# A change to a kernel

A Trainium2 kernel in Tile for eight cores. Each change is traced through the code before it is run; then its result is given, and at the end why.

## The inputs

From the reference program:

~~~python
kernel_name = 'mk_xattn_ffn_d1_seqx_r4_bb3742'
~~~

The reference program's inputs, by name, type and shape, before any split over the cores:

~~~text
x: bfloat16 [4, 512, 512]
ctx_512: bfloat16 [4, 512, 128]
L0_xattn_W0: bfloat16 [8, 128, 64]
L0_xattn_a_self0: bfloat16 [8, 64]
L0_xattn_a_neigh0: bfloat16 [8, 64]
L0_xattn_b0: bfloat16 [8, 64]
L0_xattn_W1: bfloat16 [8, 512, 64]
L0_xattn_a_self1: bfloat16 [8, 64]
L0_xattn_a_neigh1: bfloat16 [8, 64]
L0_xattn_b1: bfloat16 [8, 64]
L0_ffn_gate_w: bfloat16 [16, 512]
L0_ffn_expert_up_w: bfloat16 [16, 704, 512]
L0_ffn_expert_down_w: bfloat16 [16, 512, 352]
L0_ffn_shared_up_w: bfloat16 [1408, 512]
L0_ffn_shared_down_w: bfloat16 [512, 704]
~~~

## The kernel

This version passes the check below.

~~~python
import concourse.bass as bass
import concourse.tile as tile
from concourse import mybir
from concourse.masks import make_identity
from contextlib import ExitStack
from concourse.libnrt import PhysicalAddress, get_dma_mask_from_physical, logical_to_physical_core_id
F32 = mybir.dt.float32
BF = mybir.dt.bfloat16
I32 = mybir.dt.int32
U32 = mybir.dt.uint32
ACT = mybir.ActivationFunctionType
ALU = mybir.AluOpType
AX = mybir.AxisListType
GROUPS = [4, 4, 4, 2, 1, 1]
def input_shard_spec():
    return {
        "x": (("core_a", "core_b"), None, None),
        "ctx_512": (("core_a", "core_b"), None, None),
    }
def kernel(tc, ins, outs):
    nc = tc.nc
    x = ins["x"]
    ctx = ins["ctx_512"]
    out = outs[0]
    V = nc.vector
    S = nc.scalar
    T = nc.tensor
    with ExitStack() as es:
        cpool = es.enter_context(tc.sbuf_pool(name="const", bufs=1))
        wpool = es.enter_context(tc.sbuf_pool(name="wts", bufs=1))
        ppool = es.enter_context(tc.sbuf_pool(name="persist", bufs=1))
        psA = es.enter_context(tc.psum_pool(name="psA", bufs=1))
        acc = [psA.tile([128, 512], F32, name=f"acc{t}") for t in range(2)]
        U = [psA.tile([128, 2, 256], F32, name=f"U{c}") for c in range(3)]
        M = [psA.tile([128, 512], F32, name=f"M{k}") for k in range(3)]
        fp = es.enter_context(tc.sbuf_pool(name="ffn", bufs=2))
        ges = ExitStack()
        gpool = ges.enter_context(tc.sbuf_pool(name="gat", bufs=1))
        tpool = ges.enter_context(tc.sbuf_pool(name="tmp", bufs=2))
        xt = gpool.tile([128, 4, 512], BF, name="xt")
        xv = x[0].rearrange("(t p) d -> p t d", p=128)
        ctxn = gpool.tile([128, 4, 128], BF, name="ctxn")
        w0 = gpool.tile([128, 8, 64], BF, name="w0")
        bb = gpool.tile([1, 2, 512], BF, name="bb")
        gwn = gpool.tile([16, 512], BF, name="gwn")
        w1 = gpool.tile([128, 8, 4, 64], BF, name="w1")
        av = gpool.tile([32, 64], BF, name="av")
        nc.sync.dma_start(out=xt[:, 0, :], in_=xv[:, 0, :])
        nc.sync.dma_start(out=xt[:, 1, :], in_=xv[:, 1, :])
        nc.sync.dma_start(out=xt[:, 2:4, :], in_=xv[:, 2:4, :])
        nc.scalar.dma_start(out=ctxn[:], in_=ctx[0].rearrange("(c p) f -> p c f", p=128))
        nc.sync.dma_start(out=w0[:], in_=ins["L0_xattn_W0"].rearrange("h f o -> f h o"))
        nc.sync.dma_start(out=bb[:, 0], in_=ins["L0_xattn_b0"].rearrange("h o -> (h o)").unsqueeze(0))
        nc.sync.dma_start(out=w1[:], in_=ins["L0_xattn_W1"].rearrange("h (p c) o -> p h c o", c=4))
        nc.sync.dma_start(out=gwn[:], in_=ins["L0_ffn_gate_w"][:, :])
        for l in range(2):
            for k, nm in enumerate(("self", "neigh")):
                nc.sync.dma_start(out=av[16 * l + 8 * k:16 * l + 8 * k + 8, :], in_=ins[f"L0_xattn_a_{nm}{l}"][:, :])
        nc.sync.dma_start(out=bb[:, 1], in_=ins["L0_xattn_b1"].rearrange("h o -> (h o)").unsqueeze(0))
        pid = nc.sync.partition_id()
        pid2 = nc.partition_id(engines=[mybir.EngineType.SP, mybir.EngineType.Activation])
        offs = (pid % 2) * 256
        xo = ppool.tile([128, 2, 512], BF, name="xo")
        nc.sync.dma_start(out=xo[:], in_=x[0, bass.ds(offs, 256), :].rearrange("(t p) d -> p t d", p=128))
        su = wpool.tile([128, 4, 1408], BF, name="su")
        sd = wpool.tile([128, 6, 512], BF, name="sd")
        nc.sync.dma_start_transpose(out=su[:], in_=ins["L0_ffn_shared_up_w"][:, :])
        for i in range(2):
            nc.sync.dma_start_transpose(out=sd[:, 3 * i:3 * i + 2, :], in_=ins["L0_ffn_shared_down_w"][:, 352 * i:352 * i + 256])
            nc.sync.dma_start_transpose(out=sd[:, 3 * i + 2:3 * i + 3, :], in_=ins["L0_ffn_shared_down_w"][:, 352 * i + 224:352 * i + 352])
        eus, eds, where = [], [], []
        uw, dw = ins["L0_ffn_expert_up_w"], ins["L0_ffn_expert_down_w"]
        def load_group(pool, gi):
            e0 = sum(GROUPS[:gi])
            k = GROUPS[gi]
            eu = pool.tile([128, 4, k * 704], BF, name=f"eu{gi}")
            ed = pool.tile([128, 3, k * 512], BF, name=f"ed{gi}")
            nc.sync.dma_start_transpose(out=eu[:], in_=uw[e0:e0 + k].rearrange("e h d -> (e h) d"))
            dv = dw[e0:e0 + k].rearrange("e d h -> (e d) h")
            nc.sync.dma_start_transpose(out=ed[:, 0:2, :], in_=dv[:, 0:256])
            nc.sync.dma_start_transpose(out=ed[:, 2:3, :], in_=dv[:, 224:352])
            eus.append(eu)
            eds.append(ed)
            where.extend((gi, j) for j in range(k))
        for gi in range(2):
            load_group(wpool, gi)
        zz = cpool.tile([128, 512], BF, name="zz")
        nc.gpsimd.memset(zz[:], 0.0)
        ident = cpool.tile([128, 128], BF, name="ident")
        make_identity(nc, ident[:])
        ones = cpool.tile([128, 128], BF, name="ones")
        nc.gpsimd.memset(ones[:], 1.0)
        identf = cpool.tile([128, 128], F32, name="identf")
        nc.gpsimd.tensor_copy(identf[:], ident[:])
        triu = cpool.tile([128, 128], BF, name="triu")
        nc.gpsimd.affine_select(out=triu[:], in_=ones[:], pattern=[[1, 128]], compare_op=ALU.is_gt,
                                fill=0.0, base=0, channel_multiplier=-1)
        iota1 = cpool.tile([128, 256], BF, name="iota1")
        nc.gpsimd.iota(iota1[:], [[1, 256]], base=1, channel_multiplier=0, allow_small_or_imprecise_dtypes=True)
        iota16 = cpool.tile([128, 16], F32, name="iota16")
        nc.gpsimd.iota(iota16[:], [[1, 16]], base=0, channel_multiplier=0, allow_small_or_imprecise_dtypes=True)
        m32 = cpool.tile([128, 1], F32, name="m32")
        nc.gpsimd.memset(m32[:], 1.0)
        nc.gpsimd.memset(m32[0:32], 0.0)
        low = cpool.tile([128, 4, 4], F32, name="low")
        nc.gpsimd.memset(low[:], 1.0)
        nc.gpsimd.affine_select(out=low[:], in_=low[:], pattern=[[1, 4], [-1, 4]], compare_op=ALU.is_gt,
                                fill=0.0, base=0, channel_multiplier=0)
        y = ppool.tile([128, 2, 512], F32, name="y")
        xn = ppool.tile([128, 2, 512], BF, name="xn")
        xnT = ppool.tile([128, 4, 256], BF, name="xnT")
        posm = ppool.tile([128, 2, 16], F32, name="posm")
        cw = ppool.tile([128, 2, 16], F32, name="cw")
        ci = ppool.tile([1, 16], I32, name="ci")
        sgu = [ppool.tile([128, 3, 2, 256], BF, name=f"sgu{k}") for k in range(2)]
        xgs = [ppool.tile([128, 4, 256], BF, name=f"xg{k}") for k in range(2)]
        Ps = [ppool.tile([128, 2, 256], BF, name=f"P{k}") for k in range(2)]
        As = [ppool.tile([128, 3, 256], BF, name=f"a{k}") for k in range(2)]
        PTs = [ppool.tile([128, 2, 256], BF, name=f"PT{k}") for k in range(3)]
        has2 = ppool.tile([128, 16], F32, name="has2")
        yys = [ppool.tile([128, 2, 512], BF, name=f"yy{k}") for k in range(2)]
        onesc = cpool.tile([128, 1], F32, name="onesc")
        nc.gpsimd.memset(onesc[:], 1.0)
        mhalf = cpool.tile([128, 1], F32, name="mhalf")
        nc.gpsimd.memset(mhalf[:], -0.5)
        blk = gpool.tile([128, 2, 128], BF, name="blk")
        nc.gpsimd.memset(blk[:], 0.0)
        nc.gpsimd.memset(blk[0:64, 0, :], 1.0)
        nc.gpsimd.memset(blk[64:128, 1, :], 1.0)
        asel0 = gpool.tile([32, 16], F32, name="asel0")
        nc.gpsimd.memset(asel0[:], 0.0)
        for base in (0, -8):
            nc.gpsimd.affine_select(out=asel0[:].rearrange("p (a l j) -> p a l j", a=2, l=2), in_=asel0[:].rearrange("p (a l j) -> p a l j", a=2, l=2),
                                    pattern=[[-1, 2], [-16, 2], [-2, 4]], compare_op=ALU.not_equal, fill=1.0, base=base, channel_multiplier=1)
        oh = gpool.tile([128, 4, 512], BF, name="oh")
        ohT = gpool.tile([128, 4, 512], BF, name="ohT")
        zT = gpool.tile([128, 512], BF, name="zT")
        h = gpool.tile([128, 4, 4, 128], BF, name="h")
        gT = gpool.tile([128, 4, 256], BF, name="gT")
        gwb = gpool.tile([128, 4, 16], BF, name="gwb")
        mx8 = gpool.tile([128, 4, 8], F32, name="mx8")
        cnt = gpool.tile([128, 4], F32, name="cnt")
        rc = gpool.tile([128, 4], F32, name="rc")
        dg = gpool.tile([128, 4, 128], BF, name="dg")
        rel = [gpool.tile([128, 512], F32, name=f"rel{t}") for t in range(4)]
        e1 = [gpool.tile([128, 512], F32, name=f"e1_{t}") for t in range(2)]
        wsq = gpool.tile([128, 4, 8, 64], BF, name="wsq")
        w0sq = gpool.tile([128, 512], BF, name="w0sq")
        asq = gpool.tile([32, 64], F32, name="asq")
        an = gpool.tile([32, 1], F32, name="an")
        asel = gpool.tile([32, 16], BF, name="asel")
        wx = gpool.tile([128, 8], BF, name="wx")
        aw = gpool.tile([128, 16], F32, name="aw")
        kk = gpool.tile([128, 1], F32, name="kk")
        junk = gpool.tile([128, 512], BF, name="junk")
        junkv = gpool.tile([128, 512], BF, name="junkv")
        xs2 = gpool.tile([128, 4], F32, name="xs2")
        Lc = gpool.tile([128, 16], F32, name="Lc")
        Rc = gpool.tile([128, 16], F32, name="Rc")
        cm = gpool.tile([128, 16], F32, name="cm")
        flf = gpool.tile([1, 1], F32, name="flf")
        flag = gpool.tile([1, 1], I32, name="flag")
        s1 = gpool.tile([128, 2], F32, name="s1")
        nmean = gpool.tile([128, 2], F32, name="nmean")
        var2 = gpool.tile([128, 2], F32, name="var2")
        ve = gpool.tile([128, 2], F32, name="ve")
        rs = gpool.tile([128, 2], F32, name="rs")
        G = nc.gpsimd
        def bank_(x_):
            return x_[:].rearrange("p a b -> p (a b)") if len(x_.shape) == 3 else x_[:]
        def warm(n):
            for _ in range(n):
                T.matmul(acc[1][:], lhsT=zz[:, 0:128], rhs=zz[:], start=True, stop=True)
        def gate(ap):
            T.matmul(acc[1][0:1, 0:1], lhsT=ap, rhs=ap, start=True, stop=True)
        ms_ = tc.manual_schedule(engines={mybir.EngineType.PE, mybir.EngineType.Activation, mybir.EngineType.DVE, mybir.EngineType.Pool})
        es.enter_context(ms_)
        OC = [0, 128, 224]
        def sup_mm(i, c):
            for gu in range(2):
                r0 = 352 * i + OC[c] + 704 * gu
                for d in range(4):
                    T.matmul(U[c][:, gu, :], lhsT=su[:, d, r0:r0 + 128], rhs=xnT[:, d, :], start=(d == 0), stop=(d == 3))
        bB = [U[0], U[1], U[0], U[1]]
        bD = [M[0], M[1], M[2], acc[0]]
        def stAm(t):
            V.max(out=mx8[:, t, :], in_=xt[:, t, :])
        def stA(t):
            V.tensor_scalar(out=oh[:, t, :], in0=xt[:, t, :], scalar1=mx8[:, t, 0:1], scalar2=0.0,
                            op0=ALU.is_equal, op1=ALU.add, accum_out=cnt[:, t:t + 1])
            V.reciprocal(rc[:, t:t + 1], cnt[:, t:t + 1])
            V.tensor_scalar(out=dg[:, t, :], in0=ident[:], scalar1=rc[:, t:t + 1], scalar2=None, op0=ALU.mult)
        def stB(t):
            b = bank_(bB[t])
            for c in range(4):
                T.matmul(b[:, c * 128:(c + 1) * 128], lhsT=oh[:, t, c * 128:(c + 1) * 128], rhs=dg[:, t, :], start=True, stop=True)
            S.copy(ohT[:, :, t * 128:(t + 1) * 128], b.rearrange("p (a b) -> p a b", a=4))
        def stC(t):
            b = bank_(U[2])
            for c in range(4):
                T.matmul(b[:, 0:128], lhsT=ctxn[:, c, :], rhs=ohT[:, c, t * 128:(t + 1) * 128], start=(c == 0), stop=(c == 3))
        def zc(t):
            V.tensor_copy(zT[:, t * 128:(t + 1) * 128], bank_(U[2])[:, 0:128])
        def elu_act(r, ps):
            S.activation(out=r[:], in_=ps, func=ACT.Relu, scale=-1.0)
            S.activation(out=r[:], in_=r[:], func=ACT.Exp, scale=-1.0)
        def stD0(t):
            T.matmul(bD[t][:], lhsT=ones[0:1, :], rhs=bb[:, 0], start=True, stop=False)
        def stD(t):
            T.matmul(bD[t][:], lhsT=zT[:, t * 128:(t + 1) * 128], rhs=w0[:].rearrange("p h o -> p (h o)"), start=False, stop=True)
            elu_act(rel[t], bD[t][:])
        def stE(t):
            V.scalar_tensor_tensor(out=h[:, t].rearrange("q c p -> q p c"), in0=rel[t][:].rearrange("q (p c) -> q p c", c=4),
                                   scalar=-1.0, in1=bD[t][:].rearrange("q (p c) -> q p c", c=4), op0=ALU.add, op1=ALU.max)
        def sqx(t):
            S.activation(out=junk[:], in_=xt[:, t, :], func=ACT.Square, accum_out=xs2[:, t:t + 1])
        def sqh(c, dve):
            hc = h[:, c].rearrange("q c p -> q (c p)")
            if dve:
                V.scalar_tensor_tensor(out=junkv[:], in0=hc, scalar=1.0, in1=hc, op0=ALU.mult, op1=ALU.mult, accum_out=Rc[:, 12 + c:13 + c])
            else:
                S.activation(out=junk[:], in_=hc, func=ACT.Square, accum_out=Rc[:, 12 + c:13 + c])
        gp = [bank_(U[0]), bank_(U[1])]
        def agg(c):
            for f in range(4):
                T.matmul(gp[f // 2][:, (f % 2) * 256:(f % 2 + 1) * 256], lhsT=h[:, c, f, :], rhs=ohT[:, c, bass.ds(offpe, 256)],
                         start=(c == 0 and f % 2 == 0), stop=(c == 3), skip_group_check=True)
        half_ = gpool.tile([128, 4, 256], F32, name="half_")
        p1 = gpool.tile([128, 4], F32, name="p1")
        p2 = gpool.tile([128, 4], F32, name="p2")
        def fold(w_):
            if w_ == 256:
                G.tensor_tensor(out=half_[:], in0=xt[:, :, 0:256], in1=xt[:, :, 256:512], op=ALU.add)
            else:
                G.tensor_tensor(out=half_[:, :, 0:w_], in0=half_[:, :, 0:w_], in1=half_[:, :, w_:2 * w_], op=ALU.add)
        w1f = w1[:].rearrange("p h c o -> p c h o")
        def pool_x():
            fold(256)
            fold(128)
            w0f = w0[:].rearrange("p h o -> p (h o)")
            G.tensor_tensor(out=w0sq[:], in0=w0f, in1=w0f, op=ALU.mult)
            for c in range(2):
                G.tensor_tensor(out=wsq[:, c], in0=w1f[:, c], in1=w1f[:, c], op=ALU.mult)
            for w_ in (64, 32, 16, 8, 4, 2, 1):
                fold(w_)
        def pool_x2():
            G.tensor_scalar(out=p1[:], in0=half_[:, :, 0], scalar1=1.0 / 512, scalar2=None, op0=ALU.mult)
            G.tensor_tensor(out=p2[:], in0=mx8[:, :, 0], in1=p1[:], op=ALU.subtract)
            G.tensor_tensor(out=p1[:], in0=p1[:], in1=p1[:], op=ALU.mult)
            G.tensor_tensor(out=Lc[:, 0:4], in0=p2[:], in1=p2[:], op=ALU.mult)
            G.tensor_tensor(out=Lc[:, 4:8], in0=mx8[:, :, 0], in1=mx8[:, :, 0], op=ALU.mult)
            G.tensor_scalar(out=Rc[:, 4:8], in0=Lc[:, 0:4], scalar1=2.0 ** -14, scalar2=None, op0=ALU.mult)
            G.tensor_scalar(out=xs2[:], in0=xs2[:], scalar1=1.0001 / 512, scalar2=None, op0=ALU.mult)
            G.tensor_tensor(out=p1[:], in0=xs2[:], in1=p1[:], op=ALU.subtract)
            G.tensor_scalar(out=Rc[:, 0:4], in0=p1[:], scalar1=3.7, scalar2=3.7e-5, op0=ALU.mult, op1=ALU.add)
            for k in range(2):
                G.memset(Ps[k][:], 0.0)
                G.memset(xgs[k][:], 0.0)
                G.memset(yys[k][:, 1], 0.0)
            for k in range(3):
                G.memset(PTs[k][:, 1], 0.0)
        bw = bank_(U[2])
        def norms():
            for j in range(4):
                T.matmul(bw[:, 256 + j:257 + j], lhsT=w0sq[:, j * 128:(j + 1) * 128], rhs=ones[:, 0:1], start=True, stop=True, skip_group_check=True)
            for j in range(4):
                for c in range(4):
                    T.matmul(bw[:, 260 + j:261 + j], lhsT=wsq[:, c, 2 * j:2 * j + 2, :].rearrange("p a b -> p (a b)"), rhs=ones[:, 0:1],
                             start=(c == 0), stop=(c == 3), skip_group_check=True)
        def norms_b():
            V.tensor_copy(wx[:], bw[:, 256:264])
            V.tensor_scalar(out=asel[:], in0=asel0[:], scalar1=an[:], scalar2=None, op0=ALU.mult)
        def norms_p():
            T.matmul(bw[:, 300:316], lhsT=ones[0:32, :], rhs=asel[:], start=True, stop=True, skip_group_check=True)
            for k in range(2):
                T.matmul(bw[:, 320 + 8 * k:328 + 8 * k], lhsT=blk[:, k, :], rhs=wx[:], start=True, stop=True, skip_group_check=True)
        def norms_c():
            V.tensor_reduce(out=kk[:], in_=aw[:], axis=AX.X, op=ALU.max)
            V.reciprocal(kk[:], kk[:])
            V.tensor_scalar(out=Lc[:, 8:16], in0=kk[:].to_broadcast([128, 8]), scalar1=115500.0, scalar2=None, op0=ALU.mult)
        S.activation(out=junk[0:1, 0:1], in_=zz[0:1, 0:1], func=ACT.Exp)
        for c in range(4):
            S.activation(out=junk[:, 0:128], in_=ctxn[:, c, :], func=ACT.Square, accum_out=Rc[:, 8 + c:9 + c])
        pool_x()
        warm(8)
        offpe = (nc.tensor.partition_id() % 2) * 256
        stAm(0)
        stA(0)
        stB(0)
        sqx(0)
        warm(1)
        stD0(0)
        stAm(1)
        stA(1)
        stC(0)
        stB(1)
        sqx(1)
        stAm(2)
        zc(0)
        stD(0)
        stA(2)
        stD0(1)
        warm(1)
        stC(1)
        stB(2)
        stAm(3)
        zc(1)
        stD(1)
        stA(3)
        stD0(2)
        warm(1)
        stC(2)
        zc(2)
        stB(3)
        stD(2)
        stE(0)
        stD0(3)
        warm(1)
        stC(3)
        b = bank_(U[2])
        for c in range(4):
            T.matmul(b[:, 128 + c * 16:128 + (c + 1) * 16], lhsT=gwn[:, c * 128:(c + 1) * 128], rhs=ident[:16, :16], start=True, stop=True)
        stE(1)
        zc(3)
        stD(3)
        V.tensor_tensor(out=wsq[:, 2:4], in0=w1f[:, 2:4], in1=w1f[:, 2:4], op=ALU.mult)
        S.activation(out=asq[:], in_=av[:], func=ACT.Square, accum_out=an[:])
        sqx(2)
        sqx(3)
        pool_x2()
        agg(0)
        agg(1)
        norms()
        stE(2)
        agg(2)
        stE(3)
        norms_b()
        warm(1)
        agg(3)
        norms_p()
        sqh(3, True)
        ops_ = [M[2][:], acc[0][:]]
        for t in range(2):
            T.matmul(ops_[t], lhsT=ones[0:1, :], rhs=bb[:, 1], start=True, stop=False)
        warm(1)
        for t in range(2):
            for f in range(2):
                (S.copy if f else V.tensor_copy)(gT[:, 2 * f:2 * f + 2, t * 128:(t + 1) * 128],
                                                 gp[f].rearrange("p (a b) -> p a b", a=2)[:, :, t * 128:(t + 1) * 128])
            if t == 0:
                V.tensor_copy(aw[:], bw[:, 300:316])
        V.tensor_tensor(out=aw[:], in0=aw[:], in1=bw[:, 320:336], op=ALU.mult)
        sqh(0, False)
        sqh(1, False)
        S.copy(gwb[:].rearrange("p a b -> p (a b)"), b[:, 128:192])
        sqh(2, True)
        norms_c()
        V.tensor_tensor(out=cm[:], in0=Lc[:], in1=Rc[:], op=ALU.is_lt)
        for t in range(2):
            for f in range(4):
                if t == 1 and f == 3:
                    T.matmul(bw[0:1, 340:356], lhsT=onesc[:], rhs=cm[:], start=True, stop=True, skip_group_check=True)
                T.matmul(ops_[t].rearrange("q (h o) -> q h o", o=64), lhsT=gT[:, f, t * 128:(t + 1) * 128], rhs=w1[:, :, f, :], start=False, stop=(f == 3))
            elu_act(rel[t], ops_[t])
        V.tensor_reduce(out=flf[:], in_=bw[0:1, 340:356], axis=AX.X, op=ALU.max)
        V.tensor_scalar(out=flag[:], in0=flf[:], scalar1=0.0, scalar2=None, op0=ALU.add)
        warm(4)
        def out1():
            for t in range(2):
                V.scalar_tensor_tensor(out=e1[t][:], in0=rel[t][:], scalar=-1.0, in1=ops_[t], op0=ALU.add, op1=ALU.max)
                V.scalar_tensor_tensor(out=y[:, t, :], in0=e1[t][:], scalar=1.0, in1=xo[:, t, :], op0=ALU.mult, op1=ALU.add, accum_out=s1[:, t:t + 1])
                V.tensor_scalar(out=nmean[:, t:t + 1], in0=s1[:, t:t + 1], scalar1=-1.0 / 512, scalar2=None, op0=ALU.mult)
        vP = acc[0][:, 0:32].rearrange("p (t e) -> p t e", t=2)
        v = tpool.tile([128, 2, 16], F32, name="v")
        s = tpool.tile([128, 2, 16], F32, name="s")
        mask = tpool.tile([128, 2, 16], BF, name="mask")
        vm = tpool.tile([128, 2], F32, name="vm")
        csb = gpool.tile([128, 16], F32, name="csb")
        rsh = gpool.tile([128, 2], F32, name="rsh")
        yTh = [gpool.tile([128, 4, 128], BF, name=f"yTh{t}") for t in range(2)]
        yTl = [gpool.tile([128, 4, 128], BF, name=f"yTl{t}") for t in range(2)]
        def finish_norm():
            cs = bw[:, 384:400]
            for c in range(4):
                T.matmul(cs, lhsT=ones[:], rhs=gwb[:, c, :], start=(c == 0), stop=(c == 3), skip_group_check=True)
            S.copy(csb[:], cs)
            yv = [M[t][:].rearrange("p (a b) -> p a b", a=4) for t in range(2)]
            for t in range(2):
                S.activation(out=junk[:], in_=y[:, t, :], func=ACT.Square, bias=nmean[:, t:t + 1], accum_out=var2[:, t:t + 1])
                G.tensor_scalar(out=ve[:, t:t + 1], in0=var2[:, t:t + 1], scalar1=1.0 / 512, scalar2=1e-5, op0=ALU.mult, op1=ALU.add)
                G.tensor_tensor(out=rs[:, t:t + 1], in0=ve[:, t:t + 1], in1=mhalf[:], op=ALU.pow)
                for c in range(4):
                    T.transpose(M[t][:, c * 128:(c + 1) * 128], y[:, t, c * 128:(c + 1) * 128], identf[:])
                warm(2)
                if t == 0:
                    S.copy(yTh[0][:], yv[0])
            G.tensor_scalar(out=rsh[:], in0=rs[:], scalar1=0.5, scalar2=None, op0=ALU.mult)
            S.activation(out=junk[0:1, 0:1], in_=zz[0:1, 0:1], func=ACT.Silu)
            def logits(t):
                n = 0
                for part in (yTh, yTl):
                    for c in range(4):
                        T.matmul(vP[:, t, :], lhsT=part[t][:, c, :], rhs=gwb[:, c, :], start=(n == 0), stop=(n == 7), skip_group_check=True)
                        n += 1
            for t in range(2):
                V.tensor_scalar(out=xn[:, t, :], in0=y[:, t, :], scalar1=nmean[:, t:t + 1], scalar2=rs[:, t:t + 1], op0=ALU.add, op1=ALU.mult)
                b = bank_(U[t])
                for c in range(4):
                    T.matmul(b[:, c * 128:(c + 1) * 128], lhsT=xn[:, t, c * 128:(c + 1) * 128], rhs=ident[:], start=True, stop=True)
                bv = b.rearrange("p (a b) -> p a b", a=4)
                if t == 0:
                    S.copy(xnT[:, :, 0:128], bv)
                    V.tensor_tensor(out=yTl[0][:], in0=yv[0], in1=yTh[0][:], op=ALU.subtract)
                else:
                    S.copy(xnT[:, 0:2, 128:256], bv[:, 0:2])
                    V.tensor_copy(xnT[:, 2:4, 128:256], bv[:, 2:4])
            S.copy(yTh[1][:], yv[1])
            V.tensor_tensor(out=yTl[1][:], in0=yv[1], in1=yTh[1][:], op=ALU.subtract)
            sup_mm(0, 0)
            logits(0)
            logits(1)
        sm = []
        def tanhs():
            for t in range(2):
                S.activation(out=s[:, t], in_=v[:, t], func=ACT.Tanh, scale=rsh[:, t:t + 1], bias=sm[0][:, t:t + 1])
        def routing():
            for t in range(2):
                V.scalar_tensor_tensor(out=v[:, t], in0=csb[:], scalar=nmean[:, t:t + 1], in1=vP[:, t], op0=ALU.mult, op1=ALU.add)
            gs = tpool.tile([128, 2, 4], F32, name="gs")
            V.tensor_reduce(out=gs[:], in_=v[:].rearrange("p t (g k) -> p t g k", g=4), axis=AX.X, op=ALU.max)
            ga = gs[:].unsqueeze(2).to_broadcast([128, 2, 4, 4])
            gb = gs[:].unsqueeze(3).to_broadcast([128, 2, 4, 4])
            g1 = tpool.tile([128, 2, 4, 4], F32, name="g1")
            g2 = tpool.tile([128, 2, 4, 4], F32, name="g2")
            V.tensor_tensor(out=g2[:], in0=ga, in1=gb, op=ALU.is_ge)
            V.tensor_reduce(out=vm[:], in_=gs[:], axis=AX.X, op=ALU.max)
            V.tensor_tensor(out=g1[:], in0=ga, in1=gb, op=ALU.is_gt)
            V.tensor_tensor(out=g2[:], in0=g2[:], in1=low[:].unsqueeze(1).to_broadcast([128, 2, 4, 4]), op=ALU.mult)
            nm = tpool.tile([128, 2], F32, name="nm")
            V.scalar_tensor_tensor(out=nm[:], in0=vm[:], scalar=-1.0, in1=rsh[:], op0=ALU.mult, op1=ALU.mult)
            V.tensor_tensor(out=g1[:], in0=g1[:], in1=g2[:], op=ALU.max)
            sm.append(nm)
            rank = tpool.tile([128, 8], F32, name="rank")
            V.tensor_reduce(out=rank[:], in_=g1[:].rearrange("p t g k -> p (t g) k"), axis=AX.X, op=ALU.add)
            V.tensor_scalar(out=rank[:], in0=rank[:], scalar1=2.0, scalar2=-1e30, op0=ALU.is_ge, op1=ALU.mult)
            ms = tpool.tile([128, 2, 16], F32, name="ms")
            V.tensor_tensor(out=ms[:].rearrange("p t (g k) -> p (t g) k", g=4), in0=rank[:].unsqueeze(2).to_broadcast([128, 8, 4]),
                            in1=v[:].rearrange("p t (g k) -> p (t g) k", g=4), op=ALU.add)
            em = tpool.tile([128, 2, 8], F32, name="em")
            ei = tpool.tile([128, 2, 8], U32, name="ei")
            for t in range(2):
                V.max(out=em[:, t], in_=ms[:, t])
            for t in range(2):
                V.max_index(out=ei[:, t], in_max=em[:, t], in_values=ms[:, t])
            eif = tpool.tile([128, 2, 4], F32, name="eif")
            V.tensor_copy(eif[:], ei[:, :, 0:4])
            ohe = tpool.tile([128, 2, 4, 16], F32, name="ohe")
            V.tensor_tensor(out=ohe[:].rearrange("p t k e -> p (t k) e"), in0=iota16[:].unsqueeze(1).to_broadcast([128, 8, 16]),
                            in1=eif[:].rearrange("p t k -> p (t k)").unsqueeze(2).to_broadcast([128, 8, 16]), op=ALU.is_equal)
            with nc.allow_low_precision("0/1 values"):
                V.tensor_reduce(out=mask[:], in_=ohe[:].rearrange("p t k e -> p t e k"), axis=AX.X, op=ALU.add)
        def slots():
            pos = M[0][:, 0:32].rearrange("p (t e) -> p t e", t=2)
            ncp = M[1][:, 0:16]
            T.matmul(pos[:, 0, :], lhsT=triu[:], rhs=mask[:, 0], start=True, stop=True)
            T.matmul(pos[:, 1, :], lhsT=ones[:], rhs=mask[:, 0], start=True, stop=False)
            T.matmul(pos[:, 1, :], lhsT=triu[:], rhs=mask[:, 1], start=False, stop=True)
            for t in range(2):
                T.matmul(ncp, lhsT=ones[:], rhs=mask[:, t], start=(t == 0), stop=(t == 1))
            V.scalar_tensor_tensor(out=posm[:], in0=pos, scalar=1.0, in1=mask[:], op0=ALU.add, op1=ALU.mult)
            V.tensor_scalar(out=has2[:], in0=ncp, scalar1=128.0, scalar2=None, op0=ALU.is_gt)
            wide = tpool.tile([1, 16], F32, name="wide")
            V.tensor_scalar(out=wide[:], in0=has2[0:1], scalar1=127.0 * 65536, scalar2=65536.0, op0=ALU.mult, op1=ALU.add)
            V.scalar_tensor_tensor(out=ci[:], in0=ncp[0:1], scalar=1.0, in1=wide[:], op0=ALU.max, op1=ALU.add)
        def weights():
            den = tpool.tile([128, 2, 16], F32, name="den")
            Z = tpool.tile([128, 2], F32, name="Z")
            wsum = tpool.tile([128, 2], F32, name="wsum")
            V.tensor_scalar(out=den[:], in0=s[:], scalar1=-1.0, scalar2=1.0, op0=ALU.mult, op1=ALU.add)
            V.reciprocal(den[:], den[:])
            V.scalar_tensor_tensor(out=s[:], in0=s[:], scalar=1.0, in1=den[:], op0=ALU.add, op1=ALU.mult)
            V.tensor_tensor(out=cw[:], in0=s[:], in1=mask[:], op=ALU.mult)
            V.tensor_reduce(out=Z[:], in_=s[:], axis=AX.X, op=ALU.add)
            V.tensor_reduce(out=wsum[:], in_=cw[:], axis=AX.X, op=ALU.add)
            V.scalar_tensor_tensor(out=wsum[:], in0=Z[:], scalar=1e-20, in1=wsum[:], op0=ALU.mult, op1=ALU.add)
            V.reciprocal(wsum[:], wsum[:])
            V.tensor_tensor(out=cw[:], in0=cw[:], in1=wsum[:].unsqueeze(2).to_broadcast([128, 2, 16]), op=ALU.mult)
        def slow():
            with tc.sbuf_pool(name="slow", bufs=1) as sp:
                eps = sp.tile([128, 1], F32, name="eps")
                V.memset(eps[:], 1e-5)
                Mb = half_[:].rearrange("p a b -> p (a b)")[:, 0:512]
                ee = rel[2]
                e2 = rel[3]
                al = sp.tile([128, 512], BF, name="al")
                alT = sp.tile([128, 4, 128], BF, name="alT")
                aB = sp.tile([128, 2, 512], BF, name="aB")
                at = sp.tile([128, 2, 4, 8], F32, name="at")
                atT = sp.tile([8, 512], F32, name="atT")
                srow = sp.tile([8, 8, 128], F32, name="srow")
                V.memset(srow[:], 1.0)
                nc.gpsimd.affine_select(out=srow[:], in_=srow[:], pattern=[[-1, 8], [0, 128]], compare_op=ALU.is_equal,
                                        fill=0.0, base=0, channel_multiplier=1)
                st = sp.tile([128, 6], F32, name="st_s")
                ms4 = sp.tile([128, 4, 2], F32, name="ms4")
                small = sp.tile([128, 4], F32, name="small")
                r1 = sp.tile([128, 64], F32, name="r1")
                small8 = sp.tile([128, 8], F32, name="small8")
                mst = sp.tile([128, 2], F32, name="mst")
                sr1 = sp.tile([8, 128], F32, name="sr1")
                vf = sp.tile([128, 4, 512], F32, name="vf")
                with tc.For_i(0, 4) as t:
                    V.bn_stats(out=st[:], in_=xt[:, bass.ds(t, 1), :].rearrange("p a b -> p (a b)"))
                    V.bn_aggr(out=ms4[:, bass.ds(t, 1)].rearrange("p a b -> p (a b)"), in_=st[:])
                S.activation(out=ms4[:, :, 1], in_=ms4[:, :, 1], func=ACT.Sqrt, bias=eps[:])
                V.reciprocal(ms4[:, :, 1], ms4[:, :, 1])
                feat, xT = oh, ohT
                pa, pb, pc = U[0][:].rearrange("p a b -> p (a b)"), U[1][:].rearrange("p a b -> p (a b)"), U[2][:].rearrange("p a b -> p (a b)")
                for l in range(2):
                    for k, nm in enumerate(("self", "neigh")):
                        nc.gpsimd.dma_start(out=aB[:, k], in_=ins[f"L0_xattn_a_{nm}{l}"].rearrange("h o -> (h o)").unsqueeze(0).to_broadcast([128, 512]))
                    with tc.For_i(0, 4) as mc:
                        for c in range(1 if l == 0 else 4):
                            src = ctxn[:, bass.ds(mc, 1), :].rearrange("p a b -> p (a b)") if l == 0 else h[:, bass.ds(mc, 1), c, :].rearrange("p a b -> p (a b)")
                            T.matmul(pa[:, c * 128:(c + 1) * 128], lhsT=src, rhs=ident[:], start=True, stop=True)
                        n_ = 1 if l == 0 else 4
                        V.tensor_copy(xT[:, 0:n_, bass.ds(mc * 128, 128)], pa[:, 0:n_ * 128].rearrange("p (a b) -> p a b", b=128))
                    with tc.For_i(0, 4) as mc:
                        for c in range(n_):
                            T.matmul(pb.rearrange("q (h o) -> q h o", o=64), lhsT=xT[:, c, bass.ds(mc * 128, 128)],
                                     rhs=(w0[:] if l == 0 else w1[:, :, c, :]), start=(c == 0), stop=(c == n_ - 1))
                        V.tensor_copy(feat[:, bass.ds(mc, 1), :].rearrange("p a b -> p (a b)"), pb)
                        for k in range(2):
                            V.tensor_tensor(out=ee[:], in0=pb, in1=aB[:, k], op=ALU.mult)
                            V.tensor_reduce(out=at[:, k, bass.ds(mc, 1), :].rearrange("p a b -> p (a b)"), in_=ee[:].rearrange("p (h o) -> p h o", o=64), axis=AX.X, op=ALU.add)
                        V.tensor_copy(small8[:], at[:, 1, bass.ds(mc, 1), :].rearrange("p a b -> p (a b)"))
                        T.transpose(pc[0:8, 0:128], small8[:], identf[:])
                        V.tensor_copy(atT[:, bass.ds(mc * 128, 128)], pc[0:8, 0:128])
                    with tc.For_i(0, 4) as t:
                        V.tensor_copy(mst[:], ms4[:, bass.ds(t, 1), :].rearrange("p a b -> p (a b)"))
                        V.tensor_scalar(out=Mb, in0=xt[:, bass.ds(t, 1), :].rearrange("p a b -> p (a b)"), scalar1=mst[:, 0:1], scalar2=mst[:, 1:2], op0=ALU.subtract, op1=ALU.mult)
                        V.tensor_scalar(out=Mb, in0=Mb, scalar1=-1.0, scalar2=1.0, op0=ALU.mult, op1=ALU.add)
                        V.tensor_scalar(out=Mb, in0=Mb, scalar1=-1e10, scalar2=None, op0=ALU.mult)
                        with tc.For_i(0, 8) as hd:
                            V.tensor_copy(small[:, 0:1], at[:, 0, bass.ds(t, 1), bass.ds(hd, 1)].rearrange("p a b -> p (a b)"))
                            V.tensor_copy(sr1[:], srow[:, bass.ds(hd, 1), :].rearrange("p a b -> p (a b)"))
                            T.matmul(pa, lhsT=sr1[:], rhs=atT[:], start=True, stop=True)
                            V.tensor_scalar(out=ee[:], in0=pa, scalar1=small[:, 0:1], scalar2=None, op0=ALU.add)
                            V.scalar_tensor_tensor(out=ee[:], in0=ee[:], scalar=0.2, in1=ee[:], op0=ALU.mult, op1=ALU.max)
                            V.tensor_tensor(out=ee[:], in0=ee[:], in1=Mb, op=ALU.add)
                            V.tensor_reduce(out=small[:, 1:2], in_=ee[:], axis=AX.X, op=ALU.max)
                            V.tensor_scalar(out=ee[:], in0=ee[:], scalar1=small[:, 1:2], scalar2=None, op0=ALU.subtract)
                            S.activation(out=e2[:], in_=ee[:], func=ACT.Exp, accum_out=small[:, 2:3])
                            V.reciprocal(small[:, 3:4], small[:, 2:3])
                            V.tensor_scalar(out=al[:], in0=e2[:], scalar1=small[:, 3:4], scalar2=None, op0=ALU.mult)
                            for c in range(4):
                                T.matmul(pb[:, c * 128:(c + 1) * 128], lhsT=al[:, c * 128:(c + 1) * 128], rhs=ident[:], start=True, stop=True)
                            V.tensor_copy(alT[:].rearrange("p a b -> p (a b)"), pb)
                            po = pc[:, 0:64]
                            T.matmul(po, lhsT=ones[0:1, :], rhs=bb[:, l, bass.ds(hd * 64, 64)], start=True, stop=False)
                            for c in range(4):
                                T.matmul(po, lhsT=alT[:, c, :], rhs=feat[:, c, bass.ds(hd * 64, 64)], start=False, stop=(c == 3))
                            S.activation(out=r1[:], in_=po, func=ACT.Relu, scale=-1.0)
                            S.activation(out=r1[:], in_=r1[:], func=ACT.Exp, scale=-1.0)
                            if l == 0:
                                V.scalar_tensor_tensor(out=h[:, bass.ds(t, 1), :, bass.ds(hd * 16, 16)].rearrange("q a c p -> q (a p) c"),
                                                       in0=r1[:].rearrange("q (p c) -> q p c", c=4), scalar=-1.0,
                                                       in1=po.rearrange("q (p c) -> q p c", c=4), op0=ALU.add, op1=ALU.max)
                            else:
                                V.scalar_tensor_tensor(out=vf[:, bass.ds(t, 1), bass.ds(hd * 64, 64)].rearrange("q a f -> q (a f)"),
                                                       in0=r1[:], scalar=-1.0, in1=po, op0=ALU.add, op1=ALU.max)
                offv = (nc.vector.partition_id() % 2) * 2
                for t in range(2):
                    V.memset(rel[t][:], 0.0)
                    V.tensor_copy(ops_[t].unsqueeze(1), vf[:, bass.ds(offv + t, 1), :])
                S.activation(out=small[:, 2:3], in_=small[:, 1:2], func=ACT.Exp)
        fl = nc.values_load(flag[0:1, 0:1], engines=[mybir.EngineType.PE, mybir.EngineType.Activation, mybir.EngineType.DVE, mybir.EngineType.Pool, mybir.EngineType.SP],
                            skip_runtime_bounds_check_because="compared with zero only")
        with tc.If(fl > 0):
            slow()
        out1()
        finish_norm()
        routing()
        mi = [0]
        def bank():
            mi[0] += 1
            return M[mi[0] % 3]
        def mul(c, a, par):
            V.tensor_tensor(out=a[:, c], in0=sgu[par][:, c, 0, :], in1=sgu[par][:, c, 1, :], op=ALU.mult)
        def glu(c, a, par, rA=None):
            sg, uc = sgu[par][:, c, 0, :], sgu[par][:, c, 1, :]
            fa = (lambda ap: ap.shape_from_register(rA)) if rA is not None else (lambda ap: ap)
            S.activation(out=fa(sg), in_=fa(U[c][:, 0, :]), func=ACT.Silu)
            if c == 2:
                S.activation(out=fa(uc), in_=fa(U[c][:, 1, :]), func=ACT.Copy, scale=m32[:])
            else:
                S.activation(out=fa(uc), in_=fa(U[c][:, 1, :]), func=ACT.Copy)
            if rA is None or c < 2:
                mul(c, a, par)
        def sup(i, a, cs):
            for c in cs:
                if i > 0 or c > 0:
                    sup_mm(i, c)
                glu(c, a, i)
        def sdown(i, a):
            for t in range(2):
                for c in range(3):
                    T.matmul(acc[t][:], lhsT=a[:, c, t * 128:(t + 1) * 128], rhs=sd[:, 3 * i + c, :],
                             start=(i == 0 and c == 0), stop=False, skip_group_check=True)
        def reg(eng, e, idx, shapes):
            _, (r,) = nc.values_load_multi_w_load_instructions(
                ci[0:1, e:e + 1], engines=[eng.engine], min_val=65537, max_val=128 * 65536 + 256,
                skip_runtime_bounds_check_because="counts of 256 tokens, clamped to at least 1 where they are made")
            shapes = shapes(r)
            srs = [eng.shape_register(idx + i) for i in range(len(shapes))]
            eng.move_shape(srs, shapes)
            return srs
        def prep(e):
            m_pe = reg(T, e, 3 * (e % 4), lambda r: [[(1, r % 65536)], [(1, r // 65536)], [(1, r // 65536 * 4)]])
            m_act = reg(S, e, 3 * (e % 4), lambda r: [[(1, r % 65536)], [(1, r // 65536), (128, 2)], [(1, r // 65536 * 4)]])
            n_dve = reg(V, e, e % 4, lambda r: [[(1, r % 65536)]])[0]
            P = Ps[e % 2]
            dgw = fp.tile([128, 2, 128], BF, name="dgw")
            for t in range(2):
                nc.gpsimd.tensor_scalar(out=dgw[:, t, :], in0=ident[:], scalar1=cw[:, t, e:e + 1], scalar2=None, op0=ALU.mult)
                V.tensor_scalar(out=P[:, t, :], in0=iota1[:], scalar1=posm[:, t, e:e + 1], scalar2=None, op0=ALU.is_equal)
            return m_pe, n_dve, m_act, dgw
        def gather(e, pr, last=None):
            (n_pe, *m_pe), n_dve, (_, *m_act), dgw = pr
            xg, P = xgs[e % 2], Ps[e % 2]
            for d2 in range(2):
                b = bank()
                for k in range(2):
                    d = 2 * d2 + k
                    for t in range(2):
                        T.matmul(b[:, k * 256:(k + 1) * 256].shape_from_register(n_pe), lhsT=xn[:, t, d * 128:(d + 1) * 128],
                                 rhs=P[:, t, :].shape_from_register(n_pe), start=(t == 0), stop=(t == 1))
                if d2 == 1 and last is not None:
                    mul(2, As[last % 2], last % 2)
                for k in range(2):
                    V.tensor_copy(xg[:, 2 * d2 + k, :].shape_from_register(n_dve), b[:, k * 256:(k + 1) * 256].shape_from_register(n_dve))
            b = bank()
            PT = PTs[e % 3]
            for t in range(2):
                T.matmul(b[:, t * 128:(t + 1) * 128], lhsT=P[:, t, 0:128], rhs=dgw[:, t, :], start=True, stop=True)
            for t in range(2):
                T.matmul(b[:, 256 + t * 128:256 + (t + 1) * 128].shape_from_register(m_pe[0]), lhsT=P[:, t, 128:256],
                         rhs=dgw[:, t, :].shape_from_register(m_pe[0]), start=True, stop=True)
            V.tensor_copy(PT[:, 0], b[:, 0:256])
            S.activation(out=PT[:, 1, :].rearrange("p (t k) -> p t k", t=2).shape_from_register(m_act[0]),
                         in_=b[:, 256:512].rearrange("p (t k) -> p t k", t=2).shape_from_register(m_act[0]), func=ACT.Copy)
            return PT, m_pe[1], m_act[1]
        def eup(e, pr):
            n_pe, n_act = pr[0][0], pr[2][0]
            gi, j = where[e]
            w = eus[gi]
            xg = xgs[e % 2]
            a = As[e % 2]
            for c in range(3):
                for gu in range(2):
                    r0 = 704 * j + 352 * gu + OC[c]
                    for d in range(4):
                        T.matmul(U[c][:, gu, :].shape_from_register(n_pe), lhsT=w[:, d, r0:r0 + 128],
                                 rhs=xg[:, d, :].shape_from_register(n_pe), start=(d == 0), stop=(d == 3))
                glu(c, a, e % 2, n_act)
            return a
        def edown(e, a, PT):
            gi, j = where[e]
            w = eds[gi]
            yy = yys[e % 2]
            _, m_pe, m_act = PT
            b1, b2 = bank(), bank()
            for c in range(3):
                T.matmul(b1[:], lhsT=a[:, c, 0:128], rhs=w[:, c, j * 512:(j + 1) * 512], start=(c == 0), stop=(c == 2))
            S.copy(yy[:, 0, 0:256], b1[:, 0:256])
            V.tensor_copy(yy[:, 0, 256:512], b1[:, 256:512])
            for c in range(3):
                T.matmul(b2[:].shape_from_register(m_pe), lhsT=a[:, c, 128:256],
                         rhs=w[:, c, j * 512:(j + 1) * 512].shape_from_register(m_pe), start=(c == 0), stop=(c == 2))
            S.activation(out=yy[:, 1].shape_from_register(m_act), in_=b2[:].shape_from_register(m_act), func=ACT.Copy, scale=has2[:, e:e + 1])
        def scat(e, PT_):
            PT, m_pe, _ = PT_
            yy = yys[e % 2]
            for t in range(2):
                T.matmul(acc[t][:], lhsT=PT[:, 0, t * 128:(t + 1) * 128], rhs=yy[:, 0], start=False, stop=False, skip_group_check=True)
                T.matmul(acc[t][:].shape_from_register(m_pe), lhsT=PT[:, 1, t * 128:(t + 1) * 128],
                         rhs=yy[:, 1].shape_from_register(m_pe), start=False, stop=(e == 15), skip_group_check=True)
        as_ = As
        sup(0, as_[0], (0, 1, 2))
        sup(1, as_[1], (0,))
        tanhs()
        sup(1, as_[1], (1,))
        slots()
        weights()
        ges.close()
        wpool2 = es.enter_context(tc.sbuf_pool(name="wts2", bufs=1, reuse_waits="tile"))
        for gi in range(2, len(GROUPS)):
            load_group(wpool2, gi)
        sup(1, as_[1], (2,))
        pr = prep(0)
        sdown(0, as_[0])
        PT = gather(0, pr)
        sdown(1, as_[1])
        nxt = prep(1)
        late = None
        for e in range(16):
            a = eup(e, pr)
            pr = nxt
            nPT = gather(e + 1, pr, e) if e < 15 else mul(2, a, 1)
            if late is not None:
                scat(*late)
            if e < 14:
                nxt = prep(e + 2)
            edown(e, a, PT)
            late = (e, PT)
            PT = nPT
        scat(*late)
        mine = fp.tile([128, 2, 512], BF, name="mine", bufs=1)
        every = eus[0][:].rearrange("p a b -> p (a b)")[:, 0:8192].rearrange("p (r t d) -> p r t d", t=2, r=8)
        send_to_first(tc, nc, V, every, mine, y, acc, out, pid2)
def send_to_first(tc, nc, V, every, mine, y, acc, out, pid):
    ov = out.rearrange("b (h t p) d -> p (b h) t d", h=2, t=2, p=128)
    with tc.collective(replica_groups=[list(range(8))], shared_outs=[every], sems=8) as cc:
        for t in range(2):
            V.tensor_tensor(out=mine[:, t, :], in0=y[:, t, :], in1=acc[t][:], op=ALU.add)
        for arm in tc.SwitchCoreId([mybir.EngineType.Pool], n=256):
            rank = arm.logical % 8
            phys = [logical_to_physical_core_id(arm.logical - rank + r, arm.node_id_4, trn_type="TRN2") for r in range(8)]
            first = PhysicalAddress.from_phys(phys[0])
            masks = [get_dma_mask_from_physical(p, phys[0]) for p in phys]
            if rank > 0:
                for t in range(2):
                    cc.remote_dma(every[:, rank, t, :], mine[:, t, :], remote_sem=cc.sems[rank], pid=first.pnc, routing_id=first.rid,
                                  dma_engine_mask=masks[rank])
            else:
                cc.wait_entry_barrier(synchronizes=[every])
                for r in (7, 6, 5, 4, 1, 3, 2):
                    cc.wait_inc(cc.sems[r], 2 * bin(masks[r]).count("1"), acquire=[every[:, r]])
    with tc.If(pid == 0):
        nc.sync.dma_start(out=ov[:, 0], in_=mine[:])
        for i, r in enumerate((7, 6, 5, 4, 1, 3, 2)):
            (nc.sync if i % 2 else nc.scalar).dma_start(out=ov[:, r], in_=every[:, r])
~~~

## The check

Each version is built for the chip and then run in the instruction-level simulator with its race detector on. The run must end, and the outputs must be finite and agree with the reference within bounds. A version can fail by a data race, a semaphore race, a deadlock, NaN or inf, wrong values, a read of memory that it has not written, or a refusal by the build. The simulator fills memory that was never written with NaN and refuses most reads of bytes that still belong to an earlier tile. Tile gives a tile its slot at its first write; tiles of one tag take their slots in the order in which the code first writes them, while other ready work may be reordered; a deadlock over slots is found when the kernel is built. The race detector takes semaphore waits and drains, with what follows from them, as order. Queue order serves between TensorE's matmuls and transposes, except in the row-tile case below; on another engine it does not order a compute instruction's write after an earlier compute instruction's read, whatever the distance. It also counts as data races, when nothing orders them, two engines on one PSUM bank and 32-partition quadrant, reads included; two matmuls from different row tiles of one tiling mode into one bank and quadrant; and two Pool instructions in which different Q7 cores both read or both write the same 16 partitions, the cores being counted from each operand's start partition. A wait on an engine's compute instruction covers its earlier compute instructions. Most reads of SBUF or PSUM bytes last written under another tensor's name are refused, padding included.

## Change 1, to the kernel above

~~~diff
--- before.py
+++ after.py
@@ -363,7 +363,7 @@
                 T.matmul(ops_[t].rearrange("q (h o) -> q h o", o=64), lhsT=gT[:, f, t * 128:(t + 1) * 128], rhs=w1[:, :, f, :], start=False, stop=(f == 3))
             elu_act(rel[t], ops_[t])
         V.tensor_reduce(out=flf[:], in_=bw[0:1, 340:356], axis=AX.X, op=ALU.max)
-        V.tensor_scalar(out=flag[:], in0=flf[:], scalar1=0.0, scalar2=None, op0=ALU.add)
+        V.tensor_scalar(out=flag[:], in0=flf[:], scalar1=1.0, scalar2=None, op0=ALU.add)
         warm(4)
         def out1():
             for t in range(2):
~~~

### Trace

1. The diff has one hunk. In `V.tensor_scalar(out=flag[:], in0=flf[:], scalar1=1.0, ...)` the added constant goes from 0.0 to 1.0. It touches `flag` ([1,1] I32, SBUF) and its reader `values_load`, hence `tc.If(fl > 0)`. No tile, bank, tag or shape changes.

2. Value of the flag. `flf` is the max over 16 columns of `bw[0:1, 340:356]`, which `onesc` × `cm` fills with counts of 0/1 values from `is_lt`. So `flf` lies in 0..128 and `flag` in 1..129. `fl > 0` holds on every core, and `slow()` always runs. An fp32 1.0 written to int32 is exact. The old value 0 would have skipped the block, so all of `slow()` now has to be traced.

3. Are the tiles of `slow()` written before they are read? `srow` gets a memset and then a select that keeps 1 where p equals hd. `ms4` is filled for t=0..3 by `bn_aggr`. `at` and `atT` are filled for mc=0..3 before the head loop. `aB` comes by DMA. `Mb` is half_'s first 512 columns, under half_'s own name. `rel[2]` and `rel[3]` are fully rewritten as `ee` and `e2`. Nothing is read unwritten.

4. Layer 0, shapes. At mc=0, `pa[:, 0:128]` is the transpose of `ctxn[:, 0]`, which goes to `xT[:, 0, 0:128]`; at mc=3 it goes to columns 384:512. `pb` is rows × (8,64), copied to `feat[:, mc]`. For hd=7, `sr1` selects row 7 of `atT`, and `po` uses columns 448:512 of `feat` and `bb[:, 0]`. The result lands in `h[:, t, :, 112:128]`, p-major with c inner, matching `w1`'s "(p c)". Layer 1 transposes four c blocks and accumulates four matmuls. The indices agree.

5. PSUM banks and order. `pa`, `pb`, `pc` are U[0], U[1], U[2], one bank each, and no two accumulation groups are open at once in one of them. The matmuls all start at partition 0, so no second row tile arises. `bw`'s last content is read into `flf` before the branch. Tile makes the cross-engine waits, the loops' back edges being barriers. No race shows.

6. Does softmax give the right values? `Mb` is (LN(x)−1)·1e10. At a row maximum near 3 it is about 2e10, where one fp32 step is 2048, so small logits vanish in it and ties stay ties. `ee` minus its max is 0 at the maxima and hugely negative elsewhere, so Exp gives 1 or 0. This is the same one-hot average as the fast path, except that `feat` is rounded to bf16 in both layers. That adds error of order 2^-9, which might move a close routing choice. Whether it passes the bounds cannot be read from the code.

7. The exit of the block: `V.memset(rel[t][:], 0.0)` and a copy of `vf[:, offv+t]` into `ops_[t]`. `out1` then forms max(−1, elu), which is elu itself. With `offv` 0 or 2, the tiles read are 0,1 or 2,3, agreeing with `offs`. Correct.

8. The remaining line is `S.activation(out=small[:, 2:3], in_=small[:, 1:2], func=ACT.Exp)`. What does column 1 hold? Its last writer is the `tensor_reduce` max of `ee` at l=1, t=3, hd=7, after `Mb` was added and before the max is subtracted from `ee`. It is the raw maximum, near (3−1)·1e10 = 2e10. For a row of 512 values with any spread the top normalised value normally exceeds 1, so the number is positive and far above 88, where fp32 exp overflows. Scale is 1 and no bias shrinks it.

9. So that Exp writes +inf into `small[:, 2:3]`. No later line reads that column, as the block ends there, so the output is not fed by it. It is still an inf written by an instruction on the way, on every core and on any schedule, and the branch was not bound to run before. Within the loops, every other Exp has an argument at or below zero.

10. Weighing. The branch is now certain, and its indexing and ordering hold. The overflow in the closing Exp is certain from the numbers and comes before the output. Extra bf16 rounding is a possible but lesser fault. The doubt is whether an inf in a dead column counts; if it does not, the version likely passes. The forecast is a stop on a non-finite value.

Verdict before the run: it produces NaN or inf (chance of passing: 42 in 100).

### Result

The version produced NaN or inf.

~~~text
concourse.bass_interp.WorkerFailure: Worker process crashed during simulation: 1 (exit code 1), 2 (exit code 1), 3 (exit code 1), 4 (exit code 1), 5 (exit code 1), 6 (exit code 1), 7 (exit code 1), 8 (exit code 1)
Worker 1 raised bass_rust.NonfiniteError: dt.float32@small_516_set+1:[[4, 128], [1, 1]]_acted has 128 nonfinite elements, 100%
(The other workers' errors are in this exception's `raised`, and on stderr.)
~~~

## Trying a fix

Steps 8 and 9 of the trace found this fault. The message's `small...+1` with `[[4, 128], [1, 1]]` is column 1 of `small`, the closing Exp's input near 2e10; `_acted` is its result, non-finite in all 128 partitions. Column 3, a reciprocal of a sum of at least 1, stays bounded.

~~~diff
--- before.py
+++ after.py
@@ -574,5 +574,5 @@
                     V.memset(rel[t][:], 0.0)
                     V.tensor_copy(ops_[t].unsqueeze(1), vf[:, bass.ds(offv + t, 1), :])
-                S.activation(out=small[:, 2:3], in_=small[:, 1:2], func=ACT.Exp)
+                S.activation(out=small[:, 2:3], in_=small[:, 3:4], func=ACT.Exp)
         fl = nc.values_load(flag[0:1, 0:1], engines=[mybir.EngineType.PE, mybir.EngineType.Activation, mybir.EngineType.DVE, mybir.EngineType.Pool, mybir.EngineType.SP],
                             skip_runtime_bounds_check_because="compared with zero only")
~~~

Column 3 is the reciprocal of a sum between 1 and 512, so its Exp lies between 1 and e, and `fl > 0` still runs the block. The other Exps have arguments at or below zero. No tile or byte count is added. The remaining risk is the one hidden so far: `feat` rounded to bf16 may move a close routing choice, or a race may show in the later part. Both seem less likely than a pass. Chance of passing: 82 in 100.

The patched version passed the check.

The run confirms that the non-finite value came from the closing Exp alone, and that the values of `slow()` agree within the bounds and no race shows; the patched version was not run on a chip. The patch cures the fault: the Exp now gets a bounded input and still runs, and `flag` still forces the branch. It adds no order and gives up nothing of the change. The code shows no other Exp to mend.

## Why change 1 failed

The check's rule decides the case: no `S.activation` may produce an inf, even one in a column that nothing reads later. The message shows it for this Exp's `_acted` result; the stated check says only that outputs must be finite and that a version can fail by NaN or inf.

The kernel above has the same closing Exp inside `slow()`. Since that version passed, `flag` was evidently 0 there and `tc.If(fl > 0)` skipped the block.

On a chip the inf would sit in an unread column and only the checker objects.

The trace in hindsight. Steps 8 and 9 decided it, with the right column, writer and magnitude; the bound 88, and step 6's fp32 step of 2048 at 2e10, recount correctly. Step 6 is false in saying the slow path equals the fast one "except that `feat` is rounded to bf16 in both layers": the fast path rounds the averages to bf16 in `zT` and `gT` before the weights are applied, a rounding that the slow path lacks; the slow path rounds `feat`, after the weights, instead. Its open doubt is settled: the patched version still forces `slow()`, and its values agree within bounds. Step 10's doubt whether an inf in a dead column counts is settled too: it does.

To carry over. When a change forces a branch that was normally skipped, follow the range of every result in it that can overflow, such as an Exp's, including one that nothing reads.
